# A change to a kernel

A Trainium2 kernel in raw Bass for eight cores. Each change is traced through the code before it is run; then its result is given, and at the end why.

## The kernel

This version passes the check below. Parts that the changes do not touch are left out, as marked.

~~~python
from contextlib import ExitStack
import concourse.bass as bass
from concourse import mybir
from concourse.alu_op_type import AluOpType as ALU
F32 = mybir.dt.float32
F32R = mybir.dt.float32r
BF16 = mybir.dt.bfloat16
U32 = mybir.dt.uint32
ACT = mybir.ActivationFunctionType
AX_X = mybir.AxisListType.X
CORES = 8
P = 128
T = 256
C = 128
H = 16
D = C // H
# ... lines 17 to 23 stand in the diff
NEG = -1.0e37
DMA = 16
LEAD = 3
EARLY = 9
WARM_UP = 24
CROSS, SELF = 0, 1
def join_stats(nc, dve, stats, joined, mean, var_eps, joined_1, joined_2, eps_done, count):
    nc.vector.tensor_tensor(joined[:, :, 0:2], stats[:, :, 1:3], stats[:, :, 4:6], ALU.add)
    nc.vector.tensor_tensor(joined[:, :, 2], stats[:, :, 1], stats[:, :, 4], ALU.subtract).then_inc(joined_1, 1)
    dve.wait_ge(joined_1, count)
    nc.vector.tensor_scalar(mean, joined[:, :, 0], 0.5, None, ALU.mult)
    nc.vector.tensor_scalar(joined[:, :, 3], joined[:, :, 1], 1.0 / C, EPS, ALU.mult, ALU.add)
    nc.vector.scalar_tensor_tensor(joined[:, :, 4], joined[:, :, 2], 0.25, joined[:, :, 2], ALU.mult,
# ... lines 37 to 43 stand in the diff
    TAIL = TC - (NCH - 1) * P
    KEYS = T + TC
    KW = T + NCH * P
    STEPS = (NCH - 1) // PAIR + 2
    assert (NCH - 1) % PAIR == 0
    NG = B * GROUPS
    ALL = NG * STEPS
    QUARTERS = 4
    QW = TC // QUARTERS
    LAST_W = TC - (QUARTERS - 1) * QW
# ... lines 54 to 56 left out
    BANKS = 3
    SUB = B * T // P
    E, HID = w["ffn_w"].shape[0], w["rw1"].shape[1]
    M, NE = HID // P, E + 1
    HALVED = 2
    WIDE_FROM = GROUP * (ALL - 10)
    SMALL_BANK = BANKS + 1
    def score_bank(number):
        if number >= WIDE_FROM:
            return (number - WIDE_FROM) % (BANKS + 1)
        s, k = divmod(number, GROUP)
        if k < BANKS:
            return k
        done, d = divmod(s - 1, STEPS)
        small = d in (1, STEPS - LEAD) or (done, d) in ((GROUPS, 2), (GROUPS, 3), (GROUPS + 1, 3), (GROUPS + 1, 4))
        return 0 if small else SMALL_BANK
    def bank_before(number):
        before = number - 1
        while score_bank(before) != score_bank(number):
            before -= 1
        return before
    def hidden_no(e, m, b):
# ... lines 79 to 88 stand in the diff
    def ahead(s):
        n, pos = divmod(s + LEAD, STEPS)
        if n == 0:
            first, last = (EARLY + (NU - EARLY) * t // (STEPS - LEAD) for t in (s, s + 1))
        else:
            first, last = sum(UNITS_AHEAD[:pos]), sum(UNITS_AHEAD[:pos + 1])
        return n + 1, list(range(first, last))
    with ExitStack() as ctx:
        def sb(name, shape, dt=F32):
            return ctx.enter_context(nc.sbuf_tensor(name, shape, dt))
        def psum(name, shape):
# ... lines 100 to 106 stand in the diff
        wv, wp, bv_row, bp_row, gate_in = wb[:, 0:C], wb[:, C:2 * C], wb[:, 2 * C:3 * C], wb[:, 3 * C:4 * C], wb[:, 4 * C:4 * C + 1]
        gate, bp_gated = sb("gate", [P, 1]), sb("bp_gated", [P, C])
        ident_b = sb("ident_b", [P, P], BF16)
        mask_q = sb("mask_q", [P, P], BF16)
        ident, minus_half = sb("ident", [P, P]), sb("minus_half", [P, SUB])
        x_new = sb("x_new", [P, SUB, C])
        up_hi, up_lo = sb("up_hi", [P, NE, HID], F32R), sb("up_lo", [P, NE, HID], F32R)
        down_hi, down_lo = sb("down_hi", [P, E, M, C], F32R), sb("down_lo", [P, E, M, C], F32R)
        fb = sb("fb", [P, w["fb"].shape[1]])
        up_b = fb[:, 0:NE * M].rearrange("p (e m) -> p e m", m=M)
        rw2_sb = fb[:, NE * M:NE * M + M * E].rearrange("p (m e) -> p m e", e=E)
        rb2_row, ffn_gate_in = fb[:, NE * M + M * E:NE * M + M * E + E], fb[:, NE * M + M * E + E:NE * M + M * E + E + 1]
        b2_cols = fb[:, NE * M + M * E + E + 1:NE * M + M * E + E + 1 + E]
        ffn_gate, expert_no = sb("ffn_gate", [P, 1]), sb("expert_no", [P, E])
# ... lines 121 to 127 stand in the diff
        KEY_PARTS, QUERY_PARTS = (0, 0, 1), (0, 1, 0)
        q = [sb(f"q{n}", [P, GROUP, 2, T], F32R) for n in range(QSLOTS)]
# ... lines 130 to 142 stand in the diff
        ps_m = psum("ps_m", [P, 512])
        k_flat = k_parts[:, :, :].rearrange("p a n -> p (a n)")
        kx_flat = kx[:, :, :].rearrange("p g n -> p (g n)")
# ... lines 146 to 148 left out
        q_parts_flat = q_parts[:, :, :, :, :].rearrange("p b a s n -> p (b a s n)")
        later_k = probs_flat[:, 0:2 * KEYS].rearrange("p (a n) -> p a n", a=2)
        later_q = xn[:, 0:2, :].rearrange("p t c -> p (t c)")
        TR, HW = B * T, M * B * T
# ... lines 153 to 178 left out
        ps_t = ps_y[:, :, :].rearrange("p s t -> p (s t)")
        last_banks = [ps_m, ps_h[:, 0, :]]
        score_banks = [ps_s[:, n, :] for n in range(BANKS)] + [ps_a[:, 0, :], ps_m[:, :]]
# ... lines 182 to 190 stand in the diff
        qk_ps, qk_hi, qk_lo = sem("qk_ps"), sem("qk_hi"), sem("qk_lo")
        cq_ps, cq_hi, cq_lo = sem("cq_ps"), sem("cq_hi"), sem("cq_lo")
# ... lines 193 to 203 stand in the diff
        scores_ready, exp_done, pv_done = sem("scores_ready"), sem("exp_done"), sem("pv_done")
        probs_masked = sem("probs_masked")
        y_copied, y_turned, y_rec_done, y_scaled, y_added = (
# ... lines 207 to 225 left out
        gates_stored, spread_in = sem("gates_stored"), [sem(f"spread{j}_in") for j in range(E // 2)]
# ... lines 227 to 230 left out
        NCK = -(-TC // 512)
        NCV = -(-NCH // 4)
# ... lines 233 to 241 left out
        def _(sp):
            def load_later_keys(g):
                rows = slice(g * GROUP * D, (g + 1) * GROUP * D)
                for a, part in enumerate(KEY_PARTS):
                    sp.dma_start(kx[a:P:4, g, 0:KEYS].bitcast(F32), k_rows[rows, part, :]).then_inc(kx_in[g], DMA)
            def load_keys(g, cols, done):
                rows = slice(g * GROUP * D, (g + 1) * GROUP * D)
                for a, part in enumerate(KEY_PARTS):
                    if done is kx_in[0] and a == 2 and cols.start == T:
                        sp.wait_ge(ck_lo, NCK)
# ... lines 252 to 321 stand in the diff
                sp.wait_ge(later_lo, n + 1)
                sp.dma_start(k_rows[:, :, cols], later_k[:, :, cols]).then_inc(later_k_stored, DMA)
            store_shift(0)
            for g in range(2, GROUPS):
                load_keys(g, slice(0, KEYS), kx_in[g])
            load_queries(2)
# ... lines 328 to 335 stand in the diff
                    sp.wait_ge(scores_ready, GROUP * STEPS * (n - 1))
                    load_later_keys(n - 2)
                if n + 2 < NG:
                    load_queries(n + 2)
                load_weights(n)
            for e in range(NG, NE):
                load_weights(e)
            sp.wait_ge(gates_t_done, 1)
            sp.dma_start(gate_rows, gates_t).then_inc(gates_stored, DMA)
            sp.wait_ge(gates_stored, DMA)
            for j in range(E // 2):
                src = gate_rows[2 * j:2 * j + 2, :].rearrange("(a e) n -> a e n", a=1).broadcast_to([P, 2, TR])
                sp.dma_start(spread[j], src).then_inc(spread_in[j], DMA)
# ... lines 349 to 352 left out
            sp.wait_ge(y_stored, B * DMA)
        @block.tensor
        def _(pe):
# ... lines 356 to 360 left out
            def score_bank_free(s, k):
                number = GROUP * s + k
                if number < BANKS:
                    pe.wait_ge(*read_by["s", number])
                elif score_bank(number) == SMALL_BANK:
                    after_read("m", exp_done, number + 1)
                elif number == WIDE_FROM + BANKS:
                    pe.wait_ge(unit_reduced, NU * NG)
                else:
# ... lines 370 to 386 stand in the diff
                        for j in range(2):
                            mm = pe.matmul(out[j][:, c * T:(c + 1) * T], k_k[j][:, k0:k0 + P], q_k[j][:, CROSS, :], start=True, stop=True)
                            if c == PAIR - 1:
                                mm.then_inc(scores_ready, 1)
                else:
                    own, at = (0, T) if d == STEPS - 2 else (1, 0)
                    if own == 0:
                        for j in range(2):
                            pe.matmul(out[j][:, 0:T], k_k[j][:, KW - P:KW], q_k[j][:, CROSS, :], start=True, stop=True)
                    for j in range(2):
                        pe.matmul(out[j][:, at:at + T - own * P], k_k[j][:, own * P:(own + 1) * P], q_k[j][:, SELF, own * P:T],
                                  start=True, stop=True).then_inc(scores_ready, 1)
            def unit(n, u):
                b, g = divmod(n, GROUPS)
                number = NU * n + u
# ... lines 402 to 415 stand in the diff
                    pe.wait_ge(unit_reduced, number - BANKS + 1)
                kind, qt, i, kc = UNITS[u]
# ... lines 418 to 424 stand in the diff
                    both = out.rearrange("p (h n) -> p h n", n=T)
# ... lines 426 to 432 stand in the diff
                n, d = divmod(s, STEPS)
                b, g = divmod(n, GROUPS)
                if d == 0:
                    if n > 0:
                        pe.wait_ge(y_copied, n)
                    else:
                        pe.wait_ge(y_zeroed, 1)
                        pe.wait_ge(v_ones_set, 1)
                    if g == 0:
                        pe.wait_ge(cv_done, (b + 1) * NCV)
# ... lines 443 to 445 left out
                else:
                    pe.wait_ge(probs_masked, 2 * n + d - (STEPS - 2) + 1)
                for c in range(PAIR if d < STEPS - 1 else 1):
                    t = PAIR * d + c
                    for i in range(GROUP):
                        p_i, v_i, y_i = probs[:, s % 2, i, :], v[b][:, t, GROUP * g + i, :], ps_y[32 * i:32 * i + VW, :, :]
                        if t < NCH:
                            keys = P if t < NCH - 1 else TAIL
                            mm = pe.matmul(y_i[:, CROSS, :], v_i[0:keys, :], p_i[0:keys, c * T:(c + 1) * T],
                                           start=(t == 0), stop=(t == NCH - 1))
                        elif t == NCH:
                            mm = pe.matmul(y_i[:, SELF, :], v_i, p_i[:, T:2 * T], start=True, stop=False)
                        else:
                            mm = pe.matmul(y_i[:, SELF, P:T], v_i, p_i[:, 0:P], start=False, stop=True)
                mm.then_inc(pv_done, 1)
# ... lines 461 to 467 stand in the diff
                after_read("m", y_scaled, n + 1)
                for st in range(2):
                    for t in range(2):
                        at = (2 * st + t) * P
                        mm = pe.transpose(ps_m[:, at:at + P], y_raw[:, st, t * P:(t + 1) * P], ident[:, :])
                mm.then_inc(y_turned, 1)
            def turn_heads(b):
                pe.wait_ge(y_added, GROUPS * (b + 1))
                after_read("m", x1_done, b + 1)
                for t in range(2):
                    mm = pe.transpose(ps_m[:, t * P:(t + 1) * P], y_tok[:, b, t, :], ident[:, :])
                mm.then_inc(yt_ps, 1)
            def project(b):
                pe.wait_ge(yt_done, b + 1)
                for t in range(2):
                    mm = pe.matmul(ps_m[:, T + t * C:T + (t + 1) * C], y_t[:, t * P:(t + 1) * P], wp, start=True, stop=True)
                mm.then_inc(out_ps, 1)
            def ck_job(b, n, name, bank):
                after_read(name, *((ck_lo, n + 1) if b == 0 else (later_hi, n + 2)))
                k0, k1 = n * 512, min((n + 1) * 512, TC)
                pe.matmul(bank[:, 0:k1 - k0], wc[:, 0:C], ctx_in[:, k0:k1], start=True, stop=True).then_inc(ck_ps, 1)
            def cv_chunk(b, ch, name, bank):
# ... lines 490 to 493 left out
                mm = pe.matmul(bank[0:keys, at * C:(at + 1) * C], ctx_in[:, ch * P:ch * P + keys],
                               wc[:, C:2 * C], start=True, stop=True)
                if at == 3 or ch == NCH - 1:
                    mm.then_inc(cv_ps, 1)
# ... lines 498 to 502 left out
            def turn_rows(b):
                pe.wait_ge(rows_n_done, b + 1)
                after_read("m", x_lo_done, b + 1)
                for t in range(2):
                    mm = pe.transpose(ps_m[:, t * P:(t + 1) * P], rows_n[:, 2 * b + t, :], ident[:, :])
                mm.then_inc(turned, 1)
            def up(e, m, b=0):
                n = hidden_no(e, m, b)
                if n < RING_H - 1:
                    pe.wait_ge(unit_reduced, NU * NG)
# ... lines 513 to 521 left out
                rows = slice(b * T, (b + 1) * T) if e < HALVED else slice(0, TR)
# ... lines 523 to 528 left out
            def router_down(b, t):
# ... lines 530 to 535 left out
                for m in range(M):
                    mm = pe.matmul(ps_t[:, t * E:(t + 1) * E], hid[0][:, m, t * P:(t + 1) * P],
# ... lines 538 to 540 left out
            def down(e, m, b=0):
# ... lines 542 to 547 left out
                rows = slice(b * T, (b + 1) * T) if e < HALVED else slice(0, TR)
# ... lines 549 to 552 left out
                mm = pe.matmul(bank, down_hi[:, e - 1, m, :], hid_lo[hs][:, m, rows], start=False, stop=(m == M - 1))
                if m == M - 1 and (e >= HALVED or b == B - 1):
                    mm.then_inc(down_ready, 1)
            def transpose_gates():
                pe.wait_ge(gates_done, 1)
                for t in range(SUB):
                    mm = pe.transpose(ps_t[0:E, t * P:(t + 1) * P], gates[:, t, :], ident[:, :])
                mm.then_inc(gates_ps, 1)
            def turn_sum():
                pe.wait_ge(added, E - 2)
                for t in range(SUB):
                    rows = slice(t * P, (t + 1) * P)
                    mm = pe.transpose(ps_t[:, rows], acc[:, rows], ident[:, :])
                mm.then_inc(sum_ps, 1)
            def turn_last():
                after_read("m", y_done, 1)
                for b in range(B):
                    pe.wait_ge(last_weighed, b + 1)
                    for t in range(2 * b, 2 * b + 2):
                        rows = slice(t * P, (t + 1) * P)
                        mm = pe.transpose(last_banks[b][:, (t - 2 * b) * P:(t - 2 * b + 1) * P], weighed[:, E % 2, rows], ident[:, :])
# ... lines 574 to 582 left out
            for t in range(SUB):
                mm = pe.transpose(ps_m[:, t * P:(t + 1) * P], xn[:, t, :], ident[:, :])
# ... lines 585 to 598 left out
            for t in range(SUB):
                mm = pe.matmul(ps_m[:, t * C:(t + 1) * C], xn_t[:, t * P:(t + 1) * P], wv, start=True, stop=True)
# ... lines 601 to 622 left out
            for s in range(ALL):
                n, units = ahead(s)
                done, d = divmod(s, STEPS)
# ... lines 626 to 668 left out
            for e in range(HALVED, NE):
                for m in range(M):
# ... lines 671 to 677 left out
                    down(e - 1, m, B - 1 if e == HALVED else 0)
            for m in range(M):
                down(E, m)
            turn_sum()
            turn_last()
# ... lines 683 to 689 stand in the diff
                n = PAIR * T if d < STEPS - 1 else P
                act.activation(probs[:, s % 2, i, 0:n], score_banks[score_bank(number)][:, 0:n], ACT.Exp, scale=SCALE).then_inc(exp_done, 1)
            def copy_y(n):
                act.wait_ge(pv_done, STEPS * (n + 1))
                if n >= 1:
                    act.wait_ge(y_turned, n)
                act.activation(y_raw[:, :, :], ps_y[:, :, :], ACT.Copy).then_inc(y_copied, 1)
            def copy_heads(b):
                act.wait_ge(yt_ps, b + 1)
                if b > 0:
                    act.wait_ge(out_ps, b)
                act.activation(y_t[:, :], ps_m[:, 0:T], ACT.Copy).then_inc(yt_done, 1)
# ... lines 702 to 709 stand in the diff
                act.activation(k_parts[:, 0, T + k0:T + k1].bitcast(F32R), bank[:, 0:k1 - k0], ACT.Copy).then_inc(ck_hi, 1)
            def cv(b, n, bank):
                act.wait_ge(cv_ps, b * NCV + n + 1)
                full = min(4 * n + 4, NCH - 1) - 4 * n
                a = None
                if full > 0:
                    a = act.activation(v[b][:, 4 * n:4 * n + full, :, 0:D],
# ... lines 717 to 728 left out
            def later_ck(n, bank):
                act.wait_ge(ck_ps, NCK + n)
                cols = LATER_COLS[n]
                act.activation(later_k[:, 1, cols], bank[:, 0:cols.stop - cols.start], ACT.Copy)
                act.activation(later_k[:, 0, cols].bitcast(F32R), bank[:, 0:cols.stop - cols.start], ACT.Copy).then_inc(later_hi, 1)
# ... lines 734 to 737 left out
            def rows_hi(b):
                act.wait_ge(turned, b + 1)
                act.activation(x_hi[:, b * T:(b + 1) * T], ps_m[:, 0:T], ACT.Copy).then_inc(x_hi_done, 1)
            def rows_of(e, b):
                return slice(b * T, (b + 1) * T) if e < HALVED else slice(0, TR)
            def silu(e, m, b=0):
                n, rows = hidden_no(e, m, b), rows_of(e, b)
                act.wait_ge(up_ready, n + 1)
                if m == 0 and e == 2:
                    act.wait_ge(logits_ps, B)
# ... lines 748 to 751 left out
            def hidden_hi(e, m, b=0):
                rows = rows_of(e, b)
                act.wait_ge(silu_done, hidden_no(e, m, b) + 1)
                act.activation(hid_hi[e % 2][:, m, rows], hid[e % 2][:, m, rows], ACT.Copy).then_inc(hid_hi_done, 1)
            def copy_gates_t():
                act.wait_ge(gates_ps, 1)
                act.activation(gates_t, ps_t[0:E, :], ACT.Copy).then_inc(gates_t_done, 1)
            s_bank, a_bank = [ps_s[:, n, :] for n in range(BANKS)], [ps_a[:, n, :] for n in range(BANKS)]
            act.wait_ge(xnt_ps, 1)
            act.activation(xn_t[:, :], ps_m[:, :], ACT.Copy).then_inc(xnt_done, 1)
# ... lines 762 to 784 left out
            for s in range(ALL):
                done, d = divmod(s, STEPS)
# ... lines 787 to 824 left out
        def _(dve):
            def reduce_unit(n, u):
                number = NU * n + u
                dve.wait_ge(unit_ready, number + 1)
                kind, qt, i, kc = UNITS[u]
                src = ps_a[:, number % BANKS, :]
                if kind == "cross":
                    out, src = max_x[:, i, qt, kc:kc + 1], src[:, 0:QW if kc < QUARTERS - 1 else LAST_W]
                else:
                    out, src = max_s[:, i:i + 2, qt], src.rearrange("p (h n) -> p h n", n=T)[:, :, 0:(qt + 1) * P]
                nc.vector.tensor_reduce(out, src, AX_X, ALU.max).then_inc(unit_reduced, 1)
            def shift_parts(n):
                dve.wait_ge(unit_reduced, NU * (n + 1))
                if n > 0:
                    dve.wait_ge(shift_ps, n)
                nc.vector.tensor_reduce(neg_max[:, :, CROSS, :], max_x[:, :, :, :], AX_X, ALU.max, negate=True)
# ... lines 841 to 849 stand in the diff
                turned = ps_m[:, :].rearrange("p (a r) -> p a r", r=32)
                nc.vector.reciprocal(y_rec[:, :], turned[:, :, D]).then_inc(y_rec_done, 1)
                dve.wait_ge(y_rec_done, n + 1)
                nc.vector.tensor_tensor(y_scaled_sb[:, :, :], turned[:, :, 0:D],
                                        y_rec[:, :].unsqueeze(2).broadcast_to([P, 4 * GROUP, D]), ALU.mult).then_inc(y_scaled, 1)
                dve.wait_ge(y_scaled, n + 1)
                halves = y_scaled_sb[:, :, :].rearrange("p (s t i) d -> p s t (i d)", s=2, t=2)
                nc.vector.tensor_tensor(y_tok[:, b, :, g * GROUP * D:(g + 1) * GROUP * D], halves[:, CROSS, :, :],
                                        halves[:, SELF, :, :], ALU.add).then_inc(y_added, 1)
# ... lines 859 to 886 left out
            def hidden_lo(e, m, b=0):
                rows = slice(b * T, (b + 1) * T) if e < HALVED else slice(0, TR)
                dve.wait_ge(hid_hi_done, parts_no(e, m, b) + 1)
                hs = e % 2
                nc.vector.tensor_tensor(hid_lo[hs][:, m, rows], hid[hs][:, m, rows], hid_hi[hs][:, m, rows].bitcast(F32),
                                        ALU.subtract).then_inc(hid_lo_done, 1)
# ... lines 893 to 900 left out
            def weigh_last(b):
                rows = slice(b * T, (b + 1) * T)
# ... lines 903 to 905 left out
                nc.vector.scalar_tensor_tensor(weighed[:, E % 2, rows], ps_o[:, (E - 1) % RING_O, rows], b2_cols[:, E - 1:E],
                                               spread[(E - 1) // 2][:, (E - 1) % 2, rows], ALU.add, ALU.mult).then_inc(last_weighed, 1)
            def best_two():
                dve.wait_ge(logits_ps, B)
# ... lines 910 to 918 left out
                nc.vector.tensor_tensor(diff, best[:, :, 0], best[:, :, 1], ALU.subtract).then_inc(diff_done, 1)
# ... lines 920 to 922 left out
            def probabilities():
# ... lines 924 to 927 left out
                nc.vector.tensor_scalar(prob[:, 1, :], half_tanh, -0.5, 0.5, ALU.mult, ALU.add).then_inc(prob_done, 1)
# ... lines 929 to 938 left out
            def add_sum():
                dve.wait_ge(sum_ps, 1)
                nc.vector.scalar_tensor_tensor(y, ps_t.rearrange("p (t c) -> p t c", c=C),
                                               ffn_gate[:, 0:1], x_new[:, :, :], ALU.mult, ALU.add).then_inc(sum_added, 1)
            def finish(b):
# ... lines 944 to 946 left out
                nc.vector.scalar_tensor_tensor(y[:, tiles, :], last_banks[b][:, 0:T].rearrange("p (t c) -> p t c", c=C),
                                               ffn_gate[:, 0:1], y[:, tiles, :], ALU.mult, ALU.add).then_inc(y_done, 1)
            def lo_part(out_lo, hi, src, bias_col):
                return nc.vector.scalar_tensor_tensor(out_lo, src, bias_col, hi, ALU.add, ALU.subtract)
            def ck(n, bank):
                dve.wait_ge(ck_hi, n + 1)
                k0, k1 = n * 512, min((n + 1) * 512, TC)
                nc.vector.tensor_tensor(k_parts[:, 1, T + k0:T + k1].bitcast(F32R), bank[:, 0:k1 - k0],
                                        k_parts[:, 0, T + k0:T + k1], ALU.subtract).then_inc(ck_lo, 1)
            def qk(bank):
                dve.wait_ge(qk_hi, 1)
# ... lines 958 to 964 stand in the diff
            a.then_inc(stats_done, 1)
            dve.wait_ge(stats_done, 1)
            join_stats(nc, dve, stats[:, :, :], joined[:, :, :], mean[:, :], var_eps[:, :], joined_1, joined_2, eps_done, 1)
            dve.wait_ge(rstd_done, 1)
            for t in range(SUB):
                a = nc.vector.tensor_scalar(xn[:, t, :], x_in[:, t, :], mean[:, t:t + 1], rstd[:, t:t + 1],
                                            ALU.subtract, ALU.mult)
# ... lines 972 to 980 left out
            dve.wait_ge(wb_in, DMA)
            for b in range(B):
                a = nc.vector.tensor_tensor(v[b][:, NCH:NCH + 2, :, 0:D],
# ... lines 984 to 989 stand in the diff
            for u in range(EARLY):
                reduce_unit(1, u)
            dve.wait_ge(gate_set, 1)
            for s in range(ALL):
                done, d = divmod(s, STEPS)
# ... lines 995 to 1047 left out
        def _(pool):
            nc.gpsimd.memset(minus_half[:, :], -0.5).then_inc(half_set, 1)
            for m in (ident, ident_b):
                nc.gpsimd.memset(m[:, :], 0.0).then_inc(idents_zero, 1)
            nc.gpsimd.memset(mask_q[:, :], 0.0).then_inc(idents_zero, 1)
            pool.wait_ge(idents_zero, 3)
# ... lines 1054 to 1060 stand in the diff
            nc.gpsimd.tensor_tensor(rstd[:, :], var_eps[:, :], minus_half[:, :], ALU.pow).then_inc(rstd_done, 1)
            pool.wait_ge(ck_ps, 1)
# ... lines 1063 to 1071 stand in the diff
            for b in range(B):
                a = nc.gpsimd.memset(v[b][:, :, :, D:VW], 1.0)
            a.then_inc(v_ones_set, 1)
            pool.wait_ge(wb_in, DMA)
            pool.wait_ge(gate_set, 1)
            nc.gpsimd.tensor_scalar(bp_gated[:, :], bp_row, gate[:, 0:1], None, ALU.mult).then_inc(bp_gated_set, 1)
            pool.wait_ge(bp_gated_set, 1)
# ... lines 1079 to 1084 stand in the diff
                    pool.wait_ge(exp_done, GROUP * (s + 1))
                    at = T * (1 - own)
                    tile = probs[:, s % 2, :, at:at + P]
                    nc.gpsimd.affine_select(out=tile, in_=tile, compare_op=ALU.is_ge, fill=0.0, base=0,
                                            pattern=[[0, GROUP], [1, P]], channel_multiplier=-1).then_inc(probs_masked, 1)
            def split_weights(e):
# ... lines 1091 to 1099 left out
                if e > 0:
                    a = nc.gpsimd.tensor_tensor(down_lo[:, e - 1, :, :], raw_down, down_hi[:, e - 1, :, :].bitcast(F32),
                                                ALU.subtract)
                a.then_inc(w_split, 1)
            def rows_rstd(b):
                pool.wait_ge(rows_eps_done, b + 1)
                tiles = slice(2 * b, 2 * b + 2)
                nc.gpsimd.tensor_tensor(rstd[:, tiles], var_eps[:, tiles], minus_half[:, tiles], ALU.pow).then_inc(rows_rstd_done, 1)
# ... lines 1108 to 1122 stand in the diff
                    rows_rstd(1)
                split_weights(n + 1)
            for e in range(2, E):
                pool.wait_ge(weighed_done, e)
                if e > 2:
                    pool.wait_ge(added, e - 2)
# ... lines 1129 to 1138 stand in the diff
    import concourse.bacc as bacc
    from concourse import mybir as _mybir
    from concourse.bass_utils import run_bass_kernel_spmd
    i = {n.replace("L0_xattn_", "").replace("L0_ffn_", ""): np.asarray(v) for n, v in inputs.items()}
    x, ctx = i["x"], i["ctx_512"]
    def rows(v):
# ... lines 1145 to 1158 left out
    ctx_t = np.concatenate([ctx.transpose(0, 2, 1), np.ones((ctx.shape[0], 1, ctx.shape[1]), ctx.dtype)], 1)
    per_core = x.shape[0] // CORES
    in_maps = []
    for core in range(CORES):
# ... lines 1163 to 1172 left out
~~~

## The check

Each version is built for the chip and then run in the instruction-level simulator with its race detector on. The run must end, and the outputs must be finite and agree with the reference within bounds. A version can fail by a data race, a semaphore race, a deadlock, NaN or inf, wrong values, a read of memory that it has not written, or a refusal by the build. The simulator fills memory that was never written with NaN and refuses most reads of bytes that still belong to an earlier tile.

## Change 1, to the kernel above

~~~diff
--- before.py
+++ after.py
@@ -17,7 +17,9 @@
 GROUP = 4
 GROUPS = H // GROUP
 HEAD_ROWS = 4 * D
-SHIFT = 3
+SHIFT, SHIFT_STEP = 3, 16
+HALF = P // 2
+HEAD_AT = (0, 2, 1, 3)
 VW = D + 1
 PAIR = 2
 EPS = 1e-5
@@ -37,7 +39,7 @@
                                    ALU.mult).then_inc(joined_2, 1)
     dve.wait_ge(joined_2, count)
     nc.vector.tensor_tensor(var_eps, joined[:, :, 3], joined[:, :, 4], ALU.add).then_inc(eps_done, 1)
-def layer(nc, x, ctx_t, w, q_rows, k_rows, gate_rows, out):
+def layer(nc, x, ctx_t, w, k_rows, gate_rows, out):
     B = x.shape[0]
     CK, TC = ctx_t.shape[1:]
     NCH = -(-TC // P)
@@ -79,10 +81,12 @@
         return b * HALVED * M + e * M + m if e < HALVED else B * HALVED * M + (e - HALVED) * M + m
     def parts_no(e, m, b):
         return b * M + m if e == 1 else B * M + (e - HALVED) * M + m
-    UNITS = [("cross", qt, i, kc) for i in range(GROUP) for qt in range(2) for kc in range(QUARTERS)]
+    UNITS = [("cross", qt, i, kc) for pair in (HEAD_AT[0:2], HEAD_AT[2:4]) for qt in range(2) for kc in range(QUARTERS) for i in pair]
     UNITS += [("self", qt, i, 0) for qt in range(2) for i in (0, 2)]
     NU = len(UNITS)
-    HEAD_UNITS = 2 * QUARTERS
+    FIRST_UNIT_OF = {UNITS.index(("cross", 0, i, 0)): k for k, i in enumerate(HEAD_AT)}
+    def half_of(i):
+        return slice(i // 2 * HALF, (i // 2 + 1) * HALF)
     UNITS_AHEAD = [5, 3, 4, 5, 4, 5, 5, 5]
     assert len(UNITS_AHEAD) == STEPS and sum(UNITS_AHEAD) == NU
     QSLOTS = 3
@@ -100,7 +104,7 @@
             return ctx.enter_context(nc.psum_tensor(name, shape, F32))
         def sem(name):
             return ctx.enter_context(nc.semaphore(name))
-        wc = sb("wc", [CK, 2 * C])
+        wc = sb("wc", [P, 2 * C])
         wa = sb("wa", [P, w["wa"].shape[1]])
         wb = sb("wb", [P, w["wb"].shape[1]])
         wq, wk, wcq, bias = wa[:, 0:C], wa[:, C:2 * C], wa[:, 2 * C:3 * C], wa[:, 3 * C:3 * C + 3]
@@ -121,7 +125,9 @@
         x_in, xn, xn_t = sb("x_in", [P, SUB, C]), sb("xn", [P, SUB, C]), sb("xn_t", [P, B * T])
         stats, joined, mean = sb("stats", [P, SUB, 6]), sb("joined", [P, SUB, 6]), sb("mean", [P, SUB])
         var_eps, rstd = sb("var_eps", [P, SUB]), sb("rstd", [P, SUB])
-        ctx_in = sb("ctx_in", [CK, TC])
+        ctx_in = sb("ctx_in", [P, TC])
+        LAST_ROWS = slice(CK - 1, P)
+        assert (CK - 1) % 32 == 0
         k_parts = sb("k_parts", [P, 2, KEYS])
         q_parts = sb("q_parts", [P, B, 2, 2, T], F32R)
         kx = sb("kx", [P, GROUPS, KW], F32R)
@@ -130,13 +136,14 @@
         v = [sb(f"v{b}", [P, NCH + 2, H, VW]) for b in range(B)]
         max_x, max_s = sb("max_x", [P, GROUP, 2, QUARTERS]), sb("max_s", [P, GROUP, 2])
         neg_max = sb("neg_max", [P, GROUP, 2, 2])
-        shift = sb("shift", [P, GROUP, 2, 4], F32R)
-        shift_t = sb("shift_t", [2 * GROUP * 4, P], F32R)
+        shift = sb("shift", [P, GROUP * 36], F32R)
+        shift_t = sb("shift_t", [P, P], F32R)
+        q_rows, head_mask = sb("q_rows", [P, 2, T], F32R), sb("head_mask", [P, GROUP])
         probs = sb("probs", [P, 2, GROUP, PAIR * T])
         y_raw = xn[:, :, :].rearrange("p (s t) c -> p s (t c)", s=2)
         y_rec, y_scaled_sb = sb("y_rec", [P, 4 * GROUP]), sb("y_scaled_sb", [P, 4 * GROUP, D])
         y_tok, y_t = sb("y_tok", [P, B, 2, C]), sb("y_t", [P, T])
-        w_raw = sb("w_raw", [P, w["ffn_w"].shape[2]])
+        w_raw = ctx_in[:, 0:w["ffn_w"].shape[2]]
         ps_s = psum("ps_s", [P, BANKS, 512])
         ps_a = psum("ps_a", [P, BANKS, 512])
         ps_y = psum("ps_y", [P, 2, T])
@@ -182,9 +189,9 @@
         wc_in, wa_in, wb_in, x_loaded = sem("wc_in"), sem("wa_in"), sem("wb_in"), sem("x_loaded")
         ctx_loaded = [sem(f"ctx{b}_loaded") for b in range(B)]
         idents_zero, idents_set, mask_set = sem("idents_zero"), sem("idents_set"), sem("mask_set")
-        half_set, q_zeroed, ones_set, pads_set, v_ones_set = (
-            sem("half_set"), sem("q_zeroed"), sem("ones_set"), sem("pads_set"), sem("v_ones_set"))
-        y_zeroed = sem("y_zeroed")
+        half_set, head_mask_set, ones_set, pads_set, v_ones_set = (
+            sem("half_set"), sem("head_mask_set"), sem("ones_set"), sem("pads_set"), sem("v_ones_set"))
+        y_zeroed, rows_zeroed = sem("y_zeroed"), sem("rows_zeroed")
         gate_set, bp_gated_set, x_plus_set = sem("gate_set"), sem("bp_gated_set"), sem("x_plus_set")
         stats_done, joined_1, joined_2, eps_done = sem("stats_done"), sem("joined_1"), sem("joined_2"), sem("eps_done")
         rstd_done, xn_done, xnt_ps, xnt_done = sem("rstd_done"), sem("xn_done"), sem("xnt_ps"), sem("xnt_done")
@@ -193,11 +200,11 @@
         ck_ps, ck_hi, ck_lo = sem("ck_ps"), sem("ck_hi"), sem("ck_lo")
         cv_ps, cv_done, v_ps, v_done = sem("cv_ps"), sem("cv_done"), sem("v_ps"), sem("v_done")
         kx_in = [sem(f"kx{g}_in") for g in range(GROUPS)]
-        q_in = [sem(f"q_slot{n}_in") for n in range(QSLOTS)]
+        q_rows_zeroed, shift_zeroed = sem("q_rows_zeroed"), sem("shift_zeroed")
+        cross_rows_in, own_rows_in, rows_in = sem("cross_rows_in"), sem("own_rows_in"), sem("rows_in")
+        first_spread, spread_done = sem("first_spread"), sem("spread_done")
         later_hi, later_lo, later_k_stored = sem("later_hi"), sem("later_lo"), sem("later_k_stored")
-        cross_q_stored, own_q_stored, later_q_stored = sem("cross_q_stored"), sem("own_q_stored"), sem("later_q_stored")
-        zero_rows_stored = sem("zero_rows_stored")
-        first_q_in, first_own_in = [sem(f"first_q{i}_in") for i in range(GROUP)], sem("first_own_in")
+        first_own_in = sem("first_own_in")
         unit_ready, unit_reduced = sem("unit_ready"), sem("unit_reduced")
         neg_done, shift_hi, shift_lo = sem("neg_done"), sem("shift_hi"), sem("shift_lo")
         shift_ps, shift_t_done, shift_in = sem("shift_ps"), sem("shift_t_done"), sem("shift_in")
@@ -252,70 +259,49 @@
                     if a == 0:
                         sp.wait_ge(ones_set, g + 1)
                     sp.dma_start(kx[a:P:4, g, cols].bitcast(F32), k_parts[rows, part, cols]).then_inc(done, DMA)
-            def store_queries(b, kinds, done):
-                dst = q_rows[b, :, :, kinds, :].rearrange("p a s n -> p a (s n)")
-                parts = q_parts[:, b, :, kinds, :].bitcast(F32).rearrange("p a s n -> p a (s n)")
-                width = dst.shape[2]
-                sp.dma_start(dst[:, 0:3:2, :], parts[:, 0:1, :].broadcast_to([P, 2, width])).then_inc(done, DMA)
-                sp.dma_start(dst[:, 1, :], parts[:, 1, :]).then_inc(done, DMA)
-            def load_head_queries(n, i, kinds, done):
+            def load_query_rows(n, kinds, done):
                 b, g = divmod(n, GROUPS)
-                h = GROUP * g + i
-                src = q_rows[b, h * D:(h + 1) * D, :, kinds, :].rearrange("p a s n -> (p a) s n")
-                dst = q[n % QSLOTS][i * HEAD_ROWS:(i + 1) * HEAD_ROWS, i, kinds, :]
-                sp.dma_start(dst.bitcast(F32), src).then_inc(done, DMA)
+                rows = slice(g * GROUP * D, (g + 1) * GROUP * D)
+                for a, part in enumerate(QUERY_PARTS):
+                    sp.dma_start(q_rows[a:P:4, kinds, :].bitcast(F32), q_parts[rows, b, part, kinds, :].bitcast(F32)).then_inc(done, DMA)
             def load_queries(n):
-                if n < QSLOTS:
-                    sp.wait_ge(q_zeroed, n + 1)
-                else:
-                    sp.wait_ge(scores_ready, GROUP * STEPS * (n - QSLOTS + 1))
-                if n < GROUPS:
-                    sp.wait_ge(own_q_stored, 2 * DMA)
-                else:
-                    sp.wait_ge(later_q_stored, 2 * (n // GROUPS) * DMA)
-                for i in range(GROUP):
-                    load_head_queries(n, i, slice(0, 2), q_in[n % QSLOTS])
+                sp.wait_ge(spread_done, n)
+                if n == 1:
+                    sp.wait_ge(first_spread, GROUP)
+                if n == GROUPS:
+                    sp.wait_ge(later_lo, 1)
+                load_query_rows(n, slice(0, 2), rows_in)
             def store_shift(n):
                 sp.wait_ge(shift_t_done, n + 1)
-                for i in range(GROUP):
-                    dst = q[n % QSLOTS][i * HEAD_ROWS + SHIFT:(i + 1) * HEAD_ROWS:16, i, :, :].bitcast(F32)
-                    sp.dma_start(dst.rearrange("p s n -> p (s n)"), shift_t[8 * i:8 * i + 8, :].bitcast(F32)).then_inc(shift_in, DMA)
+                dst = q[n % QSLOTS][SHIFT:P:SHIFT_STEP, :, :, :].bitcast(F32).rearrange("p i s n -> p (i s n)")
+                sp.dma_start(dst, shift_t[:, :].bitcast(F32)).then_inc(shift_in, DMA)
             def load_weights(e):
-                if e >= 1:
+                if e == 0:
+                    sp.wait_ge(ck_ps, B * NCK)
+                    sp.wait_ge(cv_ps, B * NCV)
+                else:
                     sp.wait_ge(w_split, e)
                 src = w["rw1"] if e == 0 else w["ffn_w"][e - 1]
                 sp.dma_start(w_raw[:, 0:src.shape[1]], src).then_inc(w_loaded, DMA)
             sp.dma_start(x_in[:, :, :], x.rearrange("b (t p) c -> p (b t) c", p=P)).then_inc(x_loaded, DMA)
             sp.dma_start(wa[:, :], w["wa"]).then_inc(wa_in, DMA)
-            sp.dma_start(wc[:, :], w["wc"]).then_inc(wc_in, DMA)
-            sp.dma_start(ctx_in[:, :], ctx_t[0]).then_inc(ctx_loaded[0], DMA)
+            sp.wait_ge(rows_zeroed, 2)
+            sp.dma_start(wc[0:CK, :], w["wc"]).then_inc(wc_in, DMA)
+            sp.dma_start(ctx_in[0:CK, :], ctx_t[0]).then_inc(ctx_loaded[0], DMA)
             sp.wait_ge(ctx_loaded[0], DMA)
             sp.dma_start(wb[:, :], w["wb"]).then_inc(wb_in, DMA)
             sp.dma_start(fb[:, :], w["fb"]).then_inc(fb_in, DMA)
-            sp.wait_ge(q_zeroed, 1)
-            for b in range(B):
-                sp.dma_start(q_rows[b, :, 3, :, :], q[0][:, GROUP - 1, :, :].bitcast(F32)).then_inc(zero_rows_stored, DMA)
-            sp.wait_ge(q_zeroed, 1)
+            sp.wait_ge(q_rows_zeroed, 1)
             sp.wait_ge(cq_lo, 1)
-            for a, part in enumerate(QUERY_PARTS):
-                sp.dma_start(q[0][a:HEAD_ROWS:4, 0, CROSS, :].bitcast(F32), q_parts[0:D, 0, part, CROSS, :].bitcast(F32)
-                             ).then_inc(first_q_in[0], DMA)
+            load_query_rows(0, slice(CROSS, CROSS + 1), cross_rows_in)
             sp.wait_ge(ck_hi, NCK)
             load_keys(0, slice(T, KEYS), kx_in[0])
-            store_queries(0, slice(CROSS, CROSS + 1), cross_q_stored)
             for b in range(1, B):
                 sp.wait_ge(cv_ps, NCV)
-                sp.dma_start(ctx_in[:, :], ctx_t[b]).then_inc(ctx_loaded[b], DMA)
+                sp.dma_start(ctx_in[0:CK, :], ctx_t[b]).then_inc(ctx_loaded[b], DMA)
             sp.wait_ge(qk_lo, 1)
-            store_queries(0, slice(SELF, SELF + 1), own_q_stored)
-            sp.wait_ge(cross_q_stored, 2 * DMA)
-            sp.wait_ge(zero_rows_stored, B * DMA)
-            for i in range(1, GROUP):
-                load_head_queries(0, i, slice(CROSS, CROSS + 1), first_q_in[i])
+            load_query_rows(0, slice(SELF, SELF + 1), own_rows_in)
             load_keys(0, slice(0, T), first_own_in)
-            sp.wait_ge(own_q_stored, 2 * DMA)
-            for i in range(GROUP):
-                load_head_queries(0, i, slice(SELF, SELF + 1), first_own_in)
             load_keys(1, slice(0, KEYS), kx_in[1])
             load_queries(1)
             for n, cols in enumerate(LATER_COLS):
@@ -328,8 +314,6 @@
             load_weights(0)
             for n in range(1, NG):
                 store_shift(n)
-                if n == 1:
-                    store_queries(1, slice(0, 2), later_q_stored)
                 if n == 2:
                     sp.wait_ge(later_k_stored, len(LATER_COLS) * DMA)
                 if 2 <= n <= GROUPS + 1:
@@ -370,17 +354,16 @@
                     pe.wait_ge(exp_done, bank_before(number) + 1)
             def scores(s, first):
                 n, d = divmod(s, STEPS)
-                g, pair = n % GROUPS, (first, first + 1)
-                for k in pair:
+                g, pair = n % GROUPS, HEAD_AT[first:first + 2]
+                for k in (first, first + 1):
                     score_bank_free(s, k)
                 if d == 0 and first == 0:
                     if n < GROUPS:
                         pe.wait_ge(pads_set, 1)
-                    pe.wait_ge(shift_in, (n + 1) * GROUP * DMA)
-                out = [score_banks[score_bank(GROUP * s + k)] for k in pair]
-                rows = [slice(k * HEAD_ROWS, (k + 1) * HEAD_ROWS) for k in pair]
-                q_k = [q[n % QSLOTS][r, k, :, :] for r, k in zip(rows, pair)]
-                k_k = [kx[r, g, :] for r in rows]
+                    pe.wait_ge(shift_in, (n + 1) * DMA)
+                out = [score_banks[score_bank(GROUP * s + k)] for k in (first, first + 1)]
+                q_k = [q[n % QSLOTS][half_of(i), i, :, :] for i in pair]
+                k_k = [kx[half_of(i), g, :] for i in pair]
                 if d < STEPS - 2:
                     for c in range(PAIR):
                         k0 = T + (PAIR * d + c) * P
@@ -402,14 +385,15 @@
                 if n == 0:
                     if u == 0:
                         pe.wait_ge(kx_in[0], 3 * DMA)
-                    if u % HEAD_UNITS == 0 and u < GROUP * HEAD_UNITS:
-                        pe.wait_ge(first_q_in[u // HEAD_UNITS], (3 if u == 0 else 1) * DMA)
-                    if u == GROUP * HEAD_UNITS:
-                        pe.wait_ge(first_own_in, (3 + GROUP) * DMA)
+                    if u in FIRST_UNIT_OF:
+                        pe.wait_ge(first_spread, FIRST_UNIT_OF[u] + 1)
+                    if u == NU - GROUP:
+                        pe.wait_ge(first_own_in, 3 * DMA)
+                        pe.wait_ge(spread_done, 1)
                         pe.wait_ge(mask_set, 1)
                 elif u == 0:
                     pe.wait_ge(kx_in[g], (b + 1) * 3 * DMA)
-                    pe.wait_ge(q_in[n % QSLOTS], (n // QSLOTS + (n % QSLOTS > 0)) * GROUP * DMA)
+                    pe.wait_ge(spread_done, n + 1)
                 if number < BANKS:
                     pe.wait_ge(*read_by["a", number])
                 else:
@@ -418,7 +402,7 @@
                 out, q_n = ps_a[:, number % BANKS, :], q[n % QSLOTS]
                 if kind == "cross":
                     width, k0 = (QW, T + kc * QW) if kc < QUARTERS - 1 else (LAST_W, KEYS - LAST_W)
-                    mm = pe.matmul(out[:, 0:width], q_n[:, i, CROSS, qt * P:(qt + 1) * P], kx[:, g, k0:k0 + width],
+                    mm = pe.matmul(out[:, 0:width], q_n[half_of(i), i, CROSS, qt * P:(qt + 1) * P], kx[half_of(i), g, k0:k0 + width],
                                    start=True, stop=True)
                 else:
                     own = slice(qt * P, (qt + 1) * P)
@@ -426,7 +410,7 @@
                     pe.matmul(both[:, :, own], ident_b[:, :], mask_q[:, :].unsqueeze(1).broadcast_to([P, 2, P]),
                               start=True, stop=False, skip_group_check=True)
                     for h in range(2):
-                        mm = pe.matmul(both[:, h, 0:(qt + 1) * P], q_n[:, i + h, SELF, own], kx[:, g, 0:(qt + 1) * P],
+                        mm = pe.matmul(both[:, h, 0:(qt + 1) * P], q_n[half_of(i), i + h, SELF, own], kx[half_of(i), g, 0:(qt + 1) * P],
                                        start=False, stop=(h == 1), skip_group_check=True)
                 mm.then_inc(unit_ready, 1)
             def pv(s):
@@ -461,7 +445,7 @@
             def shift_job(n):
                 pe.wait_ge(shift_lo, n + 1)
                 after_read("m", shift_t_done, n + 1)
-                pe.transpose(ps_m[0:8 * GROUP, 0:P], shift[:, :, :, :].rearrange("p i a n -> p (i a n)").bitcast(F32),
+                pe.transpose(ps_m[:, 0:P], shift[:, 0:P].bitcast(F32),
                              ident[:, :]).then_inc(shift_ps, 1)
             def turn_y(n):
                 pe.wait_ge(y_copied, n + 1)
@@ -683,7 +667,7 @@
         @block.scalar
         def _(act):
             def exp(s, k):
-                number, i, d = GROUP * s + k, k, s % STEPS
+                number, i, d = GROUP * s + k, HEAD_AT[k], s % STEPS
                 if k == 0 and s >= 2:
                     act.wait_ge(pv_done, s - 1)
                 act.wait_ge(scores_ready, number + 1)
@@ -702,8 +686,8 @@
             def shift_rows(n):
                 act.wait_ge(shift_ps, n + 1)
                 if n > 0:
-                    act.wait_ge(shift_in, n * GROUP * DMA)
-                act.activation(shift_t[:, :], ps_m[0:8 * GROUP, 0:P], ACT.Copy).then_inc(shift_t_done, 1)
+                    act.wait_ge(shift_in, n * DMA)
+                act.activation(shift_t[:, :], ps_m[:, 0:P], ACT.Copy).then_inc(shift_t_done, 1)
             def ck(n, bank):
                 act.wait_ge(ck_ps, n + 1)
                 k0, k1 = n * 512, min((n + 1) * 512, TC)
@@ -841,9 +825,13 @@
                 nc.vector.tensor_scalar(neg_max[:, :, SELF, :], max_s[:, :, :], -1.0, None, ALU.mult).then_inc(neg_done, 1)
                 dve.wait_ge(neg_done, n + 1)
                 flat = neg_max[:, :, :, :].rearrange("p i s t -> p i (s t)")
-                nc.vector.tensor_copy(shift[:, :, 0, :], flat).then_inc(shift_hi, 1)
+                own = shift[:, :].rearrange("p (i x) -> p i x", i=GROUP)
+                hi, lo = own[:, :, 0:4], own[:, :, 16:20]
+                if n == 0:
+                    dve.wait_ge(shift_zeroed, 1)
+                nc.vector.tensor_copy(hi, flat).then_inc(shift_hi, 1)
                 dve.wait_ge(shift_hi, n + 1)
-                nc.vector.tensor_tensor(shift[:, :, 1, :], flat, shift[:, :, 0, :].bitcast(F32), ALU.subtract).then_inc(shift_lo, 1)
+                nc.vector.tensor_tensor(lo, flat, hi.bitcast(F32), ALU.subtract).then_inc(shift_lo, 1)
             def scale_y(n):
                 b, g = divmod(n, GROUPS)
                 dve.wait_ge(y_turned, n + 1)
@@ -958,7 +946,11 @@
                 lo_part(q_parts[:, 0, 1, SELF, :], q_parts[:, 0, 0, SELF, :].bitcast(F32), bank[:, 0:T], bias[:, 0:1])
                 lo_part(k_parts[:, 1, 0:T].bitcast(F32R), k_parts[:, 0, 0:T], bank[:, T:2 * T], bias[:, 1:2]).then_inc(qk_lo, 1)
             s_bank, a_bank = [ps_s[:, n, :] for n in range(BANKS)], [ps_a[:, n, :] for n in range(BANKS)]
+            nc.vector.memset(wc[LAST_ROWS, :], 0.0).then_inc(rows_zeroed, 1)
+            nc.vector.memset(ctx_in[LAST_ROWS, :], 0.0).then_inc(rows_zeroed, 1)
             nc.vector.memset(ps_y[:, :, :], 0.0).then_inc(y_zeroed, 1)
+            nc.vector.memset(q_rows[:, :, :].bitcast(F32), 0.0).then_inc(q_rows_zeroed, 1)
+            nc.vector.memset(shift[:, :].bitcast(F32), 0.0).then_inc(shift_zeroed, 1)
             dve.wait_ge(x_loaded, DMA)
             for t in range(SUB):
                 a = nc.vector.bn_stats(stats[:, t, :], x_in[:, t, :])
@@ -984,6 +976,11 @@
                                             ps_m[:, b * 2 * C:(b + 1) * 2 * C].rearrange("p (t h d) -> p t h d", h=H, d=D),
                                             bv_row.rearrange("p (a h d) -> p a h d", a=1, d=D).broadcast_to([P, 2, H, D]), ALU.add)
             a.then_inc(v_done, 1)
+            dve.wait_ge(head_mask_set, 3)
+            dve.wait_ge(cross_rows_in, 3 * DMA)
+            for i in HEAD_AT:
+                nc.vector.tensor_scalar(q[0][:, i, CROSS, :], q_rows[:, CROSS, :].bitcast(F32), head_mask[:, i:i + 1], None,
+                                        ALU.mult).then_inc(first_spread, 1)
             for u in range(NU):
                 reduce_unit(0, u)
             shift_parts(0)
@@ -1054,7 +1051,13 @@
             for m in (ident, ident_b):
                 nc.gpsimd.affine_select(out=m[:, :], in_=m[:, :], compare_op=ALU.not_equal, fill=1.0, base=0,
                                         pattern=[[-1, P]], channel_multiplier=1).then_inc(idents_set, 1)
-            nc.gpsimd.memset(q[0][:, :, :, :].bitcast(F32), 0.0).then_inc(q_zeroed, 1)
+            nc.gpsimd.memset(head_mask[:, :], 1.0).then_inc(head_mask_set, 1)
+            pool.wait_ge(head_mask_set, 1)
+            nc.gpsimd.affine_select(out=head_mask[:, :], in_=head_mask[:, :], compare_op=ALU.is_ge, fill=0.0, base=0,
+                                    pattern=[[-HEAD_ROWS, GROUP]], channel_multiplier=1).then_inc(head_mask_set, 1)
+            pool.wait_ge(head_mask_set, 2)
+            nc.gpsimd.affine_select(out=head_mask[:, :], in_=head_mask[:, :], compare_op=ALU.is_ge, fill=0.0, base=HEAD_ROWS - 1,
+                                    pattern=[[HEAD_ROWS, GROUP]], channel_multiplier=-1).then_inc(head_mask_set, 1)
             nc.gpsimd.memset(kx[:, 0, 0:KEYS].bitcast(F32), 1.0).then_inc(ones_set, 1)
             pool.wait_ge(half_set, 1)
             pool.wait_ge(eps_done, 1)
@@ -1063,9 +1066,6 @@
             nc.gpsimd.affine_select(out=mask_q[:, :], in_=mask_q[:, :], compare_op=ALU.is_ge, fill=NEG, base=0,
                                     pattern=[[-1, P]], channel_multiplier=1).then_inc(mask_set, 1)
             nc.gpsimd.memset(kx[:, :, KEYS:KW].bitcast(F32), 0.0).then_inc(pads_set, 1)
-            for n in range(1, QSLOTS):
-                nc.gpsimd.memset(q[n][:, :, :, :].bitcast(F32), 0.0).then_inc(q_zeroed, 1)
-            pool.wait_ge(q_zeroed, QSLOTS)
             for g in range(1, GROUPS):
                 nc.gpsimd.memset(kx[:, g, 0:KEYS].bitcast(F32), 1.0).then_inc(ones_set, 1)
             pool.wait_ge(ones_set, GROUPS)
@@ -1079,6 +1079,18 @@
             pool.wait_ge(xn_done, 1)
             nc.gpsimd.tensor_tensor(x_in[:, :, :], x_in[:, :, :], bp_gated[:, :].unsqueeze(1).broadcast_to([P, SUB, C]),
                                     ALU.add).then_inc(x_plus_set, 1)
+            def spread_queries(n):
+                if n == 0:
+                    pool.wait_ge(own_rows_in, 3 * DMA)
+                else:
+                    pool.wait_ge(rows_in, 3 * n * DMA)
+                if n >= QSLOTS:
+                    pool.wait_ge(scores_ready, GROUP * STEPS * (n - QSLOTS + 1))
+                kinds = slice(SELF if n == 0 else CROSS, SELF + 1)
+                for i in range(GROUP):
+                    a = nc.gpsimd.tensor_scalar(q[n % QSLOTS][:, i, kinds, :], q_rows[:, kinds, :].bitcast(F32),
+                                                head_mask[:, i:i + 1], None, ALU.mult)
+                a.then_inc(spread_done, 1)
             def mask_probs(n):
                 for own in range(2):
                     s = STEPS * n + STEPS - 2 + own
@@ -1108,15 +1120,20 @@
             for e in range(E):
                 a = nc.gpsimd.memset(expert_no[:, e:e + 1], float(e))
             a.then_inc(small_set, 1)
+            spread_queries(0)
             for n, cols in enumerate(LATER_COLS):
                 pool.wait_ge(later_hi, n + 1)
                 if n == 0:
                     nc.gpsimd.tensor_tensor(q_parts[:, 1, 1, SELF, :], later_q, q_parts[:, 1, 0, SELF, :].bitcast(F32), ALU.subtract)
                 nc.gpsimd.tensor_tensor(later_k[:, 1, cols].bitcast(F32R), later_k[:, 1, cols], later_k[:, 0, cols],
                                         ALU.subtract).then_inc(later_lo, 1)
+            spread_queries(1)
+            spread_queries(2)
             split_weights(0)
             for n in range(NG):
                 mask_probs(n)
+                if n + QSLOTS < NG:
+                    spread_queries(n + QSLOTS)
                 if n == GROUPS:
                     rows_rstd(0)
                 if n == NG - 1:
@@ -1129,10 +1146,9 @@
                 nc.gpsimd.tensor_tensor(acc, acc, weighed[:, e % 2, :], ALU.add).then_inc(added, 1)
 def build(nc, a, out):
     B = a["x"].shape[0]
-    q_rows = nc.dram_tensor("q_rows", [B, C, 4, 2, T], F32, kind="Internal").ap()
     gate_rows = nc.dram_tensor("gate_rows", [a["ffn_w"].shape[0], B * T], F32, kind="Internal").ap()
     k_rows = nc.dram_tensor("k_rows", [C, 2, T + a["ctx_t"].shape[2]], F32, kind="Internal").ap()
-    layer(nc, a["x"], a["ctx_t"], {n: a[n] for n in ("wc", "wa", "wb", "rw1", "ffn_w", "fb")}, q_rows, k_rows, gate_rows,
+    layer(nc, a["x"], a["ctx_t"], {n: a[n] for n in ("wc", "wa", "wb", "rw1", "ffn_w", "fb")}, k_rows, gate_rows,
           out.rearrange("b t c -> (b t) c"))
 def kernel(**inputs):
     import numpy as np
~~~

### Trace

1. The diff in order.
 - Constants: `SHIFT_STEP`, `HALF`, `HEAD_AT = (0, 2, 1, 3)`.
 - `layer` loses the DRAM `q_rows`.
 - `UNITS` is reordered; `FIRST_UNIT_OF` and `half_of` are new.
 - `wc` and `ctx_in` grow to 128 partitions with zeroed tails. `shift` becomes [P, 144], `shift_t` [P, P]. SBUF `q_rows` and `head_mask` are new. `w_raw` aliases `ctx_in`.
 - Semaphores: `q_zeroed`, `q_in` and the stored/first_q ones go; `rows_in`, `spread_done`, `first_spread` and others arrive.
 - SP: query rows go SBUF to SBUF, one shift store per n, new waits in `load_weights`.
 - PE: 64-row contractions, new waits, 128-row shift transpose.
 - ACT: head order, `shift_in` counts.
 - DVE: memsets, split hi/lo in `shift`, first spread.
 - Pool: mask building, `spread_queries`.

2. Shift layout. `own` has pitch 36, so hi sits in columns 36i+0..3 and lo in 36i+16..19; the greatest is 108+19=127, inside `shift[:, 0:P]`. The store sends `shift_t` 128x128 to 8 partitions of 2048 elements. Destination partition 3+16r takes rows 16r..16r+15, and block i within it takes rows 16r+4i+j. For head i, r=2i gives 36i+j (hi) and r=2i+1 gives 36i+16+j (lo). Other rows are the memset zeros. The flattening pairs [8, 2048] with [128, 128]; the old store paired [2, 512] with [8, 128], equal counts in both cases. The layout is exact.

3. Head mask. The first select keeps p-32i >= 0, the second 31-p+32i >= 0, so column i is 1 on partitions 32i..32i+31. Does Pool order its own reads after the third write? `pool.wait_ge(ones_set, GROUPS)` and `pool.wait_ge(bp_gated_set, 1)` wait on later Pool instructions. The Trainium skill's GPSIMD page warns that a Pool instruction is no barrier between cores, but mask and reader use the same partitions, and those waits stand between. DVE waits `head_mask_set` 3. Closed.

4. Who writes `q_rows`? DVE zeroes it, SP waits `q_rows_zeroed`, then rows a::4 for a=0,1,2 come from `q_parts` rows 32g..32g+31. Rows 3 mod 4 stay zero. Parts (0, 1, 0) match the removed hi, lo, hi store. Block i of `q` is `q_rows` times the mask, so all 128 rows of each block are written and stale shifts are cleared. For n=0 DVE writes CROSS and Pool SELF, which are disjoint.

5. Reuse counts. `load_queries(1)` waits `spread_done` 1 and `first_spread` 4; its three DMAs take `rows_in` to 48, which `spread_queries(1)` awaits. n=2 waits `spread_done` 2 and reaches 96; n=7 reaches 336. Each load follows the preceding spread, so no later increment can fill an earlier wait. For n=4, `later_lo` 1 covers the Pool write of `q_parts[:, 1, 1, SELF]`, issued just before that increment.

6. Slot reuse of `q`. Spread 3 waits `scores_ready` 32, all scores of n=0, whose first wait was `shift_in` 16; spread 7 waits 32*5=160, the scores of n=4 in slot 1. Shift store n follows the units of n, which follow spread n. `shift_rows(n)` waits `shift_in` 16n before overwriting `shift_t`; the transpose of n waits for `shift_lo`. No unordered pair appears.

7. Heads and halves. Units 0, 1 are heads 0 and 2; units 16, 17 are heads 1 and 3. `FIRST_UNIT_OF` gives waits 1, 2, 3, 4, in the DVE spreading order. NU=36, so `NU - GROUP` = 32 is the first self unit. In a 64-row half the other head's query rows are zero by the mask. Self units 0 and 2 pair heads (0,1) and (2,3), each inside one half. `exp` writes `probs` at `HEAD_AT[k]`, as the matmuls use `HEAD_AT[first:first + 2]`; reductions index by i. The PSUM page warns of different row tiles in one bank: adjacent cross units use banks number%3, and the two score outputs use different banks; a self unit's two half matmuls share one tile. Its preceding identity matmul spans all 128 rows, which overlap that tile. No collision is visible.

8. Context padding. DVE zeroes rows CK-1..127 of `wc` and `ctx_in`, SP waits `rows_zeroed` 2, DMAs overwrite 0:CK. The assertion puts the start on a multiple of 32. The second batch reloads only 0:CK, leaving zeros below. Zero times zero adds nothing.

9. `w_raw` over `ctx_in`. `load_weights(0)` waits `ck_ps` B*NCK and `cv_ps` B*NCV, the last readers. Could this wait stop SP before `store_shift(1)`? It would if batch 1's cv chunks came inside the main loop after step 8. The PE lines placing them are left out. `later_k` lives in `probs`, so the key jobs precede the exps. No cycle is shown. Width: STEPS=8 means 13 chunks and TC above 1536; a down slice of M*C equals HID, and rw1 is HID wide, so the alias fits unless HID is unusually large; the exact width is not printed.

10. Pool queue order. `spread_queries(1)` follows the later-key loop; PE's early units of n=1 need `spread_done` 2. Would PE issue those before the later key jobs? That placement is also left out, but SP waits `later_lo` before `store_shift(0)`, and DVE reduces early units after `shift_parts(0)`, which fits key jobs coming first. `spread_queries(2)` waits for `load_queries(2)`, after `store_shift(0)`, which needs only spread 0. Middle trip: spread 5 follows `mask_probs(2)`, and its rows load at SP's n=3 after `store_shift(3)`, whose units end near step 21; units 5 begin at step 29. `load_queries(5)` needs `spread_done` 5, from spread 4 after `mask_probs(1)`. Last: spread 7 after `mask_probs(4)`, rows at SP n=5. All advance.

11. Legality and space. Pool `tensor_scalar` with a [P,1] pointer and SBUF operands stays off PSUM, like `bp_gated`. `q_rows` adds 2048 bytes, `shift` 448, `head_mask` 16 per partition; the removed `w_raw` offsets them. `shift` is zeroed, and DVE waits `shift_zeroed` before the first hi write. The waits removed with `q_zeroed` guarded memsets that the full-block spreads replace.

12. Forecast. No printed line yields a fault. The riskiest new access is the weight load into `ctx_in`, closed by the `ck_ps` and `cv_ps` totals; the remaining doubt is a deadlock through the unseen PE order. A pass is the likelier outcome.

Verdict before the run: it passes the check (chance of passing: 77 in 100).

### Result

The version passed the check. It also gave the right result on a Trainium2 chip.

## Why change 1 passed

A near version failed with a data race:

~~~text
RaceCondition: Serialization hazard (Pool instruction with Q7 core 2 reading SBUF partitions 32-47 then Pool instruction with Q7 core 0 reading SBUF partitions 32-47): the earlier instruction is Pool instruction #25 and engine Pool is only synchronized with Pool instructions through #24 when the current instruction issues; two Q7 cores both reading, or both writing, the same 16 SBUF partitions at the same time can corrupt data and hang the Pool engine (seen on trn2 hardware). Make the Pool engine wait for the earlier instruction's completion before it issues the current one.
Earlier instruction:
[cut]
~~~

From that version to this one (the hunks that bear on the fault; 3 others are left out):

~~~diff
--- before.py
+++ after.py
@@ -88,6 +88,4 @@
     def half_of(i):
         return slice(i // 2 * HALF, (i // 2 + 1) * HALF)
-    def block_of(i):
-        return slice(i * HEAD_ROWS, (i + 1) * HEAD_ROWS)
     UNITS_AHEAD = [5, 3, 4, 5, 4, 5, 5, 5]
     assert len(UNITS_AHEAD) == STEPS and sum(UNITS_AHEAD) == NU
@@ -141,5 +139,5 @@
         shift = sb("shift", [P, GROUP * 36], F32R)
         shift_t = sb("shift_t", [P, P], F32R)
-        q_rows = sb("q_rows", [P, 2, T], F32R)
+        q_rows, head_mask = sb("q_rows", [P, 2, T], F32R), sb("head_mask", [P, GROUP])
         probs = sb("probs", [P, 2, GROUP, PAIR * T])
         y_raw = xn[:, :, :].rearrange("p (s t) c -> p s (t c)", s=2)
@@ -1053,5 +1052,11 @@
                 nc.gpsimd.affine_select(out=m[:, :], in_=m[:, :], compare_op=ALU.not_equal, fill=1.0, base=0,
                                         pattern=[[-1, P]], channel_multiplier=1).then_inc(idents_set, 1)
-            nc.gpsimd.memset(q[0][:, :, :, :].bitcast(F32), 0.0).then_inc(q_zeroed, 1)
+            nc.gpsimd.memset(head_mask[:, :], 1.0).then_inc(head_mask_set, 1)
+            pool.wait_ge(head_mask_set, 1)
+            nc.gpsimd.affine_select(out=head_mask[:, :], in_=head_mask[:, :], compare_op=ALU.is_ge, fill=0.0, base=0,
+                                    pattern=[[-HEAD_ROWS, GROUP]], channel_multiplier=1).then_inc(head_mask_set, 1)
+            pool.wait_ge(head_mask_set, 2)
+            nc.gpsimd.affine_select(out=head_mask[:, :], in_=head_mask[:, :], compare_op=ALU.is_ge, fill=0.0, base=HEAD_ROWS - 1,
+                                    pattern=[[HEAD_ROWS, GROUP]], channel_multiplier=-1).then_inc(head_mask_set, 1)
             nc.gpsimd.memset(kx[:, 0, 0:KEYS].bitcast(F32), 1.0).then_inc(ones_set, 1)
             pool.wait_ge(half_set, 1)
@@ -1087,5 +1089,6 @@
                 kinds = slice(SELF if n == 0 else CROSS, SELF + 1)
                 for i in range(GROUP):
-                    a = nc.gpsimd.tensor_copy(q[n % QSLOTS][block_of(i), i, kinds, :], q_rows[block_of(i), kinds, :].bitcast(F32))
+                    a = nc.gpsimd.tensor_scalar(q[n % QSLOTS][:, i, kinds, :], q_rows[:, kinds, :].bitcast(F32),
+                                                head_mask[:, i:i + 1], None, ALU.mult)
                 a.then_inc(spread_done, 1)
             def mask_probs(n):
~~~

The place most easily broken is the Pool spread of `q_rows` into one head's rows. The passing version keeps every spread on all 128 partitions: `nc.gpsimd.tensor_scalar(q[n % QSLOTS][:, i, kinds, :], q_rows[:, kinds, :].bitcast(F32),` with `head_mask[:, i:i + 1]` zeroing the other rows. Each operand starts at partition 0, so core k touches 16k to 16k+15 in each spread and in other full-height Pool instructions.

The near version copied `q_rows[block_of(i), kinds, :]`, starting at 32i. Q7 cores are counted from the operand's start, so for i=1 core 0 reads 32-47, exactly the later reader in the message. The earlier reader, core 2 on 32-47, fits an instruction starting at 0. The message is cut before naming it; the `x_in` addition is a likely candidate, but left-out lines may hold another. Pool was synchronized only through #24, not #25.

The deciding rule comes from the message: two cores must not both read, or both write, the same 16 partitions at once. The GPSIMD page adds that consecutive Pool instructions are no barrier between cores. The mask itself, started at 0, has waits between its three writes.

The trace in hindsight. The forecast was right, but the trace reached the deciding point only in part. Step 3 noted that mask and reader use the same partitions and cited the missing barrier. Neither it nor step 11 compared the spreads' start partition with the Pool instructions before them, and step 12 called the `ctx_in` load riskiest.

One false step: step 10, "which needs only spread 0". `store_shift(0)` also needs the four DVE `first_spread` increments, since units 0, 1, 16 and 17 wait 1 to 4, and SP reaches it after the `later_lo` waits. A smaller slip is in step 6: `shift_in` 16 is not the first wait of the n=0 scores, since `score_bank_free` and `pads_set` are waited on before it; the order that step relies on still holds.

Steps 9 and 10 rested on left-out PE lines, and the space offset in step 11 on an unprinted width. The pass settles those deadlock and space doubts for this version.

To carry over. When Pool work is split into blocks of partitions, compare each operand's start partition with the unwaited Pool instructions before it: a different start can put two Q7 cores on the same 16 partitions, even when both only read.
